# A change to a kernel

A Trainium2 kernel in Tile for eight cores. Each change is traced through the code before it is run; then its result is given, and at the end why.

## The inputs

From the reference program:

~~~python
kernel_name = 'mk_xattn_ffn_d1_seqx_r8_830582'
~~~

The reference program's inputs, by name, type and shape, before any split over the cores:

~~~text
x: bfloat16 [128, 64, 128]
ctx_1024: bfloat16 [128, 64, 128]
L0_xattn_Wq: bfloat16 [128, 128]
L0_xattn_bq: bfloat16 [128]
L0_xattn_Wk: bfloat16 [128, 128]
L0_xattn_bk: bfloat16 [128]
L0_xattn_Wv: bfloat16 [128, 128]
L0_xattn_bv: bfloat16 [128]
L0_xattn_Wo: bfloat16 [128, 128]
L0_xattn_bo: bfloat16 [128]
L0_ffn_weight: bfloat16 [128, 128]
L0_ffn_bias: bfloat16 [128]
L0_ffn_so_conv_w: bfloat16 [32, 4]
L0_ffn_so_conv_b: bfloat16 [32]
L0_ffn_so_gamma: bfloat16 [32]
L0_ffn_so_beta: bfloat16 [32]
L0_ffn_so_lin_w: bfloat16 [128, 32]
L0_ffn_so_lin_b: bfloat16 [128]
L0_ffn_si_conv_w: bfloat16 [32, 4]
L0_ffn_si_conv_b: bfloat16 [32]
L0_ffn_si_gamma: bfloat16 [32]
L0_ffn_si_beta: bfloat16 [32]
L0_ffn_si_lin_w: bfloat16 [128, 32]
L0_ffn_si_lin_b: bfloat16 [128]
~~~

## The kernel

This version passes the check below. Lines that stand in the diff are not repeated here, as marked.

~~~python
# ... lines 1 to 5 stand in the diff
ACTF = mybir.ActivationFunctionType
ALU = mybir.AluOpType
AX = mybir.AxisListType
EPS = 1e-5
NEG = -3.0e38
def input_shard_spec():
    return {
# ... lines 13 to 37 stand in the diff
        tc.sbuf_pool(name="work", bufs=3) as kp,
        tc.psum_pool(name="ps", bufs=2) as pp,
# ... lines 40 to 359 stand in the diff
~~~

## The check

Each version is built for the chip and then run in the instruction-level simulator with its race detector on. The run must end, and the outputs must be finite and agree with the reference within bounds. A version can fail by a data race, a semaphore race, a deadlock, NaN or inf, wrong values, a read of memory that it has not written, or a refusal by the build. The simulator fills memory that was never written with NaN and refuses most reads of bytes that still belong to an earlier tile. Tile gives a tile its slot at its first write; tiles of one tag take their slots in the order in which the code first writes them, while other ready work may be reordered; a deadlock over slots is found when the kernel is built.

## Change 1, to the kernel above

~~~diff
--- before.py
+++ after.py
@@ -1,5 +1,5 @@
+import ml_dtypes
 import numpy as np
-import concourse.bass as bass
 from concourse import mybir
 F32 = mybir.dt.float32
 BF16 = mybir.dt.bfloat16
@@ -13,25 +13,36 @@
         "x": (("core_a", "core_b", "hbm"), None, None),
         "ctx_1024": (("core_a", "core_b", "hbm"), None, None),
     }
-def _constants():
-    d = np.arange(128)
+def _const_bf16():
     ident = np.eye(128, dtype=np.float32)
-    m4 = (d[:, None] // 4 == np.arange(32)[None, :]).astype(np.float32)
-    mq = ((d[:, None] // 8) % 4 == np.arange(4)[None, :]).astype(np.float32)
-    fold = (d[:, None] % 64 == d[None, :] % 64).astype(np.float32)
-    sel = np.zeros((128, 2), np.float32)
-    for r in range(8):
-        for s in range(2):
-            sel[r * 2 + s, s] = 1.0 / 16.0
     ones_row = np.zeros((128, 128), np.float32)
     ones_row[0] = 1.0
-    return np.concatenate([ident, m4, mq, fold, sel, ones_row], axis=1)
+    return np.concatenate([ident, ones_row], axis=1).astype(ml_dtypes.bfloat16)
+def _const_f32():
+    d = np.arange(128)
+    mq = ((d[:, None] // 8) % 4 == np.arange(4)[None, :]).astype(np.float32)
+    mb = (d[:, None] // 64 == np.arange(2)[None, :]).astype(np.float32)
+    mbr = ((d[:, None] // 32) % 2 == np.arange(2)[None, :]).astype(np.float32)
+    m4 = (d[:, None] // 4 == np.arange(32)[None, :]).astype(np.float32)
+    return np.concatenate([mq, mb, mbr, m4], axis=1)
+def _const_late():
+    d = np.arange(128)
+    fold = (d[:, None] % 64 == d[None, :] % 64).astype(np.float32) / 16.0
+    ident = np.eye(128, dtype=np.float32)
+    one = np.ones((128, 128), np.float32)
+    epsr = np.tile(np.array([[0.0, EPS / 8.0]], np.float32), (128, 8))
+    return np.concatenate([fold, ident, one, epsr], axis=1)
 def kernel(tc, ins, outs):
     nc = tc.nc
     x, ctx, out = ins["x"], ins["ctx_1024"], outs[0]
     groups = [list(range(8))]
-    consts = nc.inline_tensor(_constants(), name="consts")
-    NCST = 128 + 32 + 4 + 128 + 2 + 128
+    d_cb = nc.inline_tensor(_const_bf16(), name="d_cb")
+    d_cf = nc.inline_tensor(_const_f32(), name="d_cf")
+    d_cl = nc.inline_tensor(_const_late(), name="d_cl")
+    PE = nc.tensor
+    isq = 1.0 / float(np.sqrt(np.float32(8.0)))
+    def row(n):
+        return ins[n].rearrange("(o d) -> o d", o=1)
     with (
         tc.sbuf_pool(name="w", bufs=1) as wp,
         tc.sbuf_pool(name="big", bufs=1) as bp,
@@ -40,320 +51,393 @@
     ):
         x_sb = bp.tile([128, 4, 2, 128], BF16, name="x_sb")
         c_sb = bp.tile([128, 8, 128], BF16, name="c_sb")
-        cst = wp.tile([128, NCST], F32, name="cst")
-        wqkvo = wp.tile([128, 4, 128], BF16, name="wqkvo")
+        cb = wp.tile([128, 256], BF16, name="cb")
+        cf = wp.tile([128, 40], F32, name="cf")
+        cl = wp.tile([128, 400], F32, name="cl")
+        wq = [wp.tile([128, 128], BF16, name="w_" + n) for n in "qkvo"]
         wff = wp.tile([128, 128], BF16, name="wff")
         lin = wp.tile([128, 2, 2, 32], BF16, name="lin")
-        rows = wp.tile([16, 128], BF16, name="rows")
-        linb = wp.tile([128, 256], BF16, name="linb")
-        bo_bc = wp.tile([128, 128], BF16, name="bo_bc")
-        fb_bc = wp.tile([128, 128], BF16, name="fb_bc")
-        xv = x.rearrange("(G b) (p tt) d -> G (b p) tt d", G=4, tt=2)
-        cv = ctx.rearrange("(T b) k d -> T (b k) d", b=2)
-        nc.sync.dma_start(out=x_sb[:, :, :, :], in_=xv.rearrange("G p tt d -> p G tt d"))
-        nc.scalar.dma_start(out=c_sb[:, :, :], in_=cv.rearrange("T p d -> p T d"))
-        nc.sync.dma_start(out=cst[:], in_=consts[:, :])
-        for i, n in enumerate(["Wq", "Wk", "Wv", "Wo"]):
-            eng = nc.sync if i % 2 == 0 else nc.scalar
-            eng.dma_start(out=wqkvo[:, i, :], in_=ins["L0_xattn_" + n][:, :])
-        nc.gpsimd.memset(rows[:], 0.0)
-        nc.gpsimd.memset(linb[:], 0.0)
+        rowsA = wp.tile([4, 128], BF16, name="rowsA")
+        rowsB = wp.tile([4, 128], BF16, name="rowsB")
+        lrow = wp.tile([1, 512], BF16, name="lrow")
+        xv = x.rearrange("(G b) (p tt) d -> G (b p) tt d", G=4, tt=2).rearrange("G p tt d -> p G tt d")
+        cv = ctx.rearrange("(T b) k d -> T (b k) d", b=2).rearrange("T p d -> p T d")
+        nc.sync.dma_start(out=x_sb[:, 0:2, :, :], in_=xv[:, 0:2, :, :])
+        nc.scalar.dma_start(out=c_sb[:, 0:4, :], in_=cv[:, 0:4, :])
+        nc.sync.dma_start(out=cb[:], in_=d_cb[:, :])
+        nc.scalar.dma_start(out=wq[1][:], in_=ins["L0_xattn_Wk"][:, :])
+        nc.sync.dma_start(out=wq[0][:], in_=ins["L0_xattn_Wq"][:, :])
+        nc.scalar.dma_start(out=wq[2][:], in_=ins["L0_xattn_Wv"][:, :])
+        nc.sync.dma_start(out=cf[:], in_=d_cf[:, :])
         g = nc.gpsimd
-        for i, n in enumerate(["L0_xattn_bq", "L0_xattn_bk", "L0_xattn_bv"]):
-            g.dma_start(out=rows[i : i + 1, :], in_=ins[n].rearrange("(o d) -> o d", o=1))
+        for i, n in enumerate(["bq", "bk", "bv"]):
+            g.dma_start(out=rowsA[i : i + 1, :], in_=row("L0_xattn_" + n))
+        nc.sync.dma_start(out=x_sb[:, 2:4, :, :], in_=xv[:, 2:4, :, :])
+        nc.sync.dma_start(out=c_sb[:, 4:8, :], in_=cv[:, 4:8, :])
+        nc.sync.dma_start(out=wq[3][:], in_=ins["L0_xattn_Wo"][:, :])
         for i, n in enumerate(["so", "si"]):
-            g.dma_start(
-                out=rows[3 + i : 4 + i, :],
-                in_=ins[f"L0_ffn_{n}_conv_w"].rearrange("(o g) f -> o (g f)", o=1),
-            )
-            for hf in range(2):
-                c0 = hf * 64 + i * 32
-                g.dma_start(out=rows[5:6, c0 : c0 + 32], in_=ins[f"L0_ffn_{n}_gamma"].rearrange("(o d) -> o d", o=1))
-                g.dma_start(out=rows[6:7, c0 : c0 + 32], in_=ins[f"L0_ffn_{n}_beta"].rearrange("(o d) -> o d", o=1))
-                g.dma_start(out=lin[:, hf, i, :], in_=ins[f"L0_ffn_{n}_lin_w"][:, :])
-            g.dma_start(out=linb[0:1, i * 128 : i * 128 + 128], in_=ins[f"L0_ffn_{n}_lin_b"].rearrange("(o d) -> o d", o=1))
+            g.dma_start(out=rowsB[0:1, i * 32 : i * 32 + 32], in_=row(f"L0_ffn_{n}_gamma"))
+            g.dma_start(out=rowsB[1:2, i * 32 : i * 32 + 32], in_=row(f"L0_ffn_{n}_beta"))
+            g.dma_start(out=rowsB[2 + i : 3 + i, :], in_=ins[f"L0_ffn_{n}_conv_w"].rearrange("(o g) f -> o (g f)", o=1))
+        nc.sync.dma_start(out=lrow[:, 384:512], in_=row("L0_xattn_bo"))
+        nc.sync.dma_start(out=cl[:], in_=d_cl[:, :])
         nc.sync.dma_start(out=wff[:], in_=ins["L0_ffn_weight"][:, :])
-        nc.sync.dma_start(out=bo_bc[:], in_=ins["L0_xattn_bo"].rearrange("(o d) -> o d", o=1).broadcast_to([128, 128]))
-        nc.sync.dma_start(out=fb_bc[:], in_=ins["L0_ffn_bias"].rearrange("(o d) -> o d", o=1).broadcast_to([128, 128]))
-        c_id, c_m4, c_mq, c_fold, c_sel, c_ones = (
-            cst[:, 0:128], cst[:, 128:160], cst[:, 160:164], cst[:, 164:292], cst[0:16, 292:294], cst[:, 294:422]
-        )
-        nc.scalar.preload_act_table_set("natural_log_exp_and_others")
-        ident = wp.tile([128, 128], BF16, name="ident")
-        nc.vector.tensor_copy(ident[:], c_id)
-        ones_row = wp.tile([128, 128], BF16, name="ones_row")
-        nc.vector.tensor_copy(ones_row[:], c_ones)
-        wT_ps = pp.tile([128, 4, 128], BF16, name="wT_ps", tag="mm")
-        for i in range(3):
-            nc.tensor.transpose(wT_ps[:, i, :], wqkvo[:, i, :], ident[:])
-        wo_perm = wp.tile([128, 2, 8, 8], BF16, name="wo_perm")
-        nc.gpsimd.tensor_copy(wo_perm[:], wqkvo[:, 3, :].rearrange("o (hp h2 e) -> o h2 hp e", hp=8, h2=2))
-        nc.tensor.transpose(wT_ps[:, 3, :], wo_perm[:].rearrange("o a b c -> o (a b c)"), ident[:])
+        for i, n in enumerate(["so", "si"]):
+            nc.sync.dma_start(out=lin[:, 0, i, :], in_=ins[f"L0_ffn_{n}_lin_w"][:, :])
+            nc.sync.dma_start(out=lrow[:, i * 128 : i * 128 + 128], in_=row(f"L0_ffn_{n}_lin_b"))
+        nc.sync.dma_start(out=lrow[:, 256:384], in_=row("L0_ffn_bias"))
+        ident, ones1 = cb[:, 0:128], cb[0:1, 128:256]
+        c_mq, c_mb, c_mbr, c_m4 = cf[:, 0:4], cf[:, 4:6], cf[:, 6:8], cf[:, 8:40]
+        c_fold, c_idf, c_one1, c_eps = cl[:, 0:128], cl[:, 128:256], cl[0:1, 256:384], cl[0:1, 384:400]
+        nc.scalar.preload_act_table(ACTF.Sqrt)
+        warm = wp.tile([128, 128], BF16, name="warm")
+        nc.vector.memset(warm[:], 0.0)
+        wm_ps = pp.tile([128, 128], F32, name="wm_ps", tag="av", bufs=1)
+        for i in range(30):
+            PE.matmul(wm_ps[:], warm[:], warm[:], start=True, stop=True)
+        epsc = wp.tile([128, 1], F32, name="epsc")
+        nc.vector.memset(epsc[:], EPS)
+        half = wp.tile([128, 2], F32, name="half")
+        nc.vector.memset(half[:], -0.5)
+        st1 = bp.tile([128, 8, 6], F32, name="st1")
+        mv1 = bp.tile([128, 8, 2], F32, name="mv1")
+        rs1 = bp.tile([128, 8], F32, name="rs1")
+        nb1 = bp.tile([128, 8], F32, name="nb1")
+        xn1 = bp.tile([128, 8, 128], BF16, name="xn1")
+        x8 = x_sb[:].rearrange("p a b d -> p (a b) d")
+        def ln1_stats(hf):
+            s = slice(hf * 4, hf * 4 + 4)
+            for i in range(hf * 4, hf * 4 + 4):
+                nc.vector.bn_stats(st1[:, i, :], x8[:, i, :])
+            for i in range(hf * 4, hf * 4 + 4):
+                nc.vector.bn_aggr(mv1[:, i, :], st1[:, i, :])
+            nc.scalar.activation(rs1[:, s], mv1[:, s, 1], ACTF.Sqrt, bias=epsc[:])
+            nc.vector.reciprocal(rs1[:, s], rs1[:, s])
+            nc.vector.scalar_tensor_tensor(nb1[:, s], mv1[:, s, 0], -1.0, rs1[:, s], ALU.mult, ALU.mult)
+        def ln1_apply(hf):
+            for i in range(hf * 4, hf * 4 + 4):
+                if i % 2 == 0:
+                    nc.vector.tensor_scalar(
+                        xn1[:, i, :], x8[:, i, :], mv1[:, i, 0:1], rs1[:, i : i + 1], ALU.subtract, ALU.mult)
+                else:
+                    nc.scalar.activation(
+                        xn1[:, i, :], x8[:, i, :], ACTF.Identity, bias=nb1[:, i : i + 1], scale=rs1[:, i : i + 1])
         wT = wp.tile([128, 4, 128], BF16, name="wT")
-        nc.vector.tensor_copy(wT[:], wT_ps[:])
-        vt_ps = pp.tile([128, 16], BF16, name="vt_ps", tag="mm")
-        nc.tensor.transpose(vt_ps[:], rows[:], ident[0:16, 0:16])
-        cols = wp.tile([128, 16], F32, name="cols")
-        nc.vector.tensor_copy(cols[:], vt_ps[:])
-        lt_ps = pp.tile([128, 128], BF16, name="lt_ps", tag="mm")
-        nc.tensor.transpose(lt_ps[:], lin[:].rearrange("c a b g -> c (a b g)"), ident[:])
-        LIN = wp.tile([128, 2, 256], BF16, name="LIN")
-        nc.gpsimd.memset(LIN[:], 0.0)
-        for hf in range(2):
-            for br in range(2):
-                p0 = hf * 64 + br * 32
-                nc.vector.tensor_copy(LIN[p0 : p0 + 32, hf, br * 128 : br * 128 + 128], lt_ps[p0 : p0 + 32, :])
-        cmat = wp.tile([128, 2, 32], BF16, name="cmat")
-        for br in range(2):
-            nc.vector.tensor_scalar(cmat[:, br, :], c_m4, cols[:, 3 + br : 4 + br], None, ALU.mult)
-        bvp = wp.tile([128, 2, 8, 8], BF16, name="bvp")
-        bv_b = wp.tile([128, 128], BF16, name="bv_b")
-        wov_ps = pp.tile([128, 128], F32, name="wov_ps", tag="mm")
-        woT = wp.tile([128, 128], BF16, name="woT")
-        woT_ps = pp.tile([128, 128], BF16, name="woT_ps", tag="mm")
-        nc.tensor.transpose(woT_ps[:], wqkvo[:, 3, :], ident[:])
-        nc.vector.tensor_copy(woT[:], woT_ps[:])
-        nc.gpsimd.memset(bv_b[:], 1.0)
-        nc.gpsimd.tensor_scalar(bv_b[:], bv_b[:], cols[:, 2:3], None, ALU.mult)
-        nc.tensor.matmul(wov_ps[:], bv_b[:], woT[:], start=True, stop=True)
-        bo2 = wp.tile([128, 128], F32, name="bo2")
-        nc.vector.tensor_add(bo2[:], wov_ps[:], bo_bc[:])
+        def wtr(i):
+            t = pp.tile([128, 128], BF16, name="wT_ps", tag="mm")
+            PE.transpose(t[:], wq[i][:], ident)
+            nc.vector.tensor_copy(wT[:, i, :], t[:])
         ctxT = bp.tile([128, 8, 128], BF16, name="ctxT")
-        for hf in range(2):
+        kT = bp.tile([128, 1024], BF16, name="kT")
+        vall = bp.tile([128, 8, 16, 2, 9], BF16, name="vall")
+        for b2 in range(2):
+            nc.gpsimd.tensor_copy(
+                vall[:, :, :, b2, 8].rearrange("p a b -> p (a b)"), c_mb[:, b2 : b2 + 1].broadcast_to([128, 128]))
+        def ctx_tr(hf):
             t_ps = pp.tile([128, 4, 128], BF16, name="t_ps", tag="mm")
             for i in range(4):
-                nc.tensor.transpose(t_ps[:, i, :], c_sb[:, hf * 4 + i, :], ident[:])
-            nc.scalar.copy(ctxT[:, hf * 4 : hf * 4 + 4, :], t_ps[:])
-        kT = bp.tile([128, 1024], BF16, name="kT")
-        vall = bp.tile([128, 8, 16, 2, 9], BF16, name="vall")
-        nc.gpsimd.memset(vall[:].rearrange("p a b c d -> p (a b c d)"), 0.0)
-        for b2 in range(2):
-            nc.gpsimd.memset(vall[b2 * 64 : b2 * 64 + 64, :, :, b2, 8:9], 1.0)
-        for hf in range(2):
-            k_ps = pp.tile([128, 512], F32, name="k_ps", tag="mm")
-            nc.tensor.matmul(k_ps[:], wT[:, 1, :], ctxT[:, hf * 4 : hf * 4 + 4, :], start=True, stop=True)
-            nc.vector.tensor_scalar(kT[:, hf * 512 : hf * 512 + 512], k_ps[:], cols[:, 1:2], None, ALU.add)
-        for hf in range(2):
-            v_ps = pp.tile([128, 4, 128], F32, name="v_ps", tag="mm")
+                PE.transpose(t_ps[:, i, :], c_sb[:, hf * 4 + i, :], ident)
+            nc.vector.tensor_copy(ctxT[:, hf * 4 : hf * 4 + 4, :], t_ps[:])
+        def k_proj(hf):
+            k_ps = pp.tile([128, 512], F32, name="k_ps", tag="sc")
+            PE.matmul(k_ps[:], wT[:, 1, :], ctxT[:, hf * 4 : hf * 4 + 4, :], start=True, stop=True)
+            nc.scalar.activation(kT[:, hf * 512 : hf * 512 + 512], k_ps[:], ACTF.Identity, bias=colsA[:, 1:2])
+        def v_proj(hf):
+            v_ps = pp.tile([128, 4, 128], F32, name="v_ps", tag="sc")
             for i in range(4):
-                nc.tensor.matmul(v_ps[:, i, :], ctxT[:, hf * 4 + i, :], wT[:, 2, :], start=True, stop=True)
+                PE.matmul(v_ps[:, i, :], ctxT[:, hf * 4 + i, :], wT[:, 2, :], start=True, stop=True)
             for b2 in range(2):
-                ps = slice(b2 * 64, b2 * 64 + 64)
-                nc.vector.tensor_copy(
-                    vall[ps, hf * 4 : hf * 4 + 4, :, b2, 0:8],
-                    v_ps[ps, :, :].rearrange("p t (h e) -> p t h e", e=8),
-                )
-        def layernorm(src, dst, ntile, nm):
-            st = kp.tile([128, ntile, 6], F32, name="st_" + nm, tag="st")
-            mv = kp.tile([128, ntile, 2], F32, name="mv_" + nm, tag="mv")
-            rs = kp.tile([128, ntile], F32, name="rs_" + nm, tag="rs")
-            for i in range(ntile):
-                nc.vector.bn_stats(st[:, i, :], src(i))
-            for i in range(ntile):
-                nc.vector.bn_aggr(mv[:, i, :], st[:, i, :])
-            nc.vector.tensor_scalar(rs[:], mv[:, :, 1], EPS, None, ALU.add)
-            nc.scalar.activation(rs[:], rs[:], ACTF.Ln)
-            nc.scalar.activation(rs[:], rs[:], ACTF.Exp, scale=-0.5)
-            for i in range(ntile):
-                nc.vector.tensor_scalar(dst(i), src(i), mv[:, i, 0:1], rs[:, i : i + 1], ALU.subtract, ALU.mult)
-        xn1 = bp.tile([128, 4, 2, 128], BF16, name="xn1")
-        xnT = bp.tile([128, 4, 128, 2], BF16, name="xnT")
+                nc.scalar.activation(
+                    vall[:, hf * 4 : hf * 4 + 4, :, b2, 0:8],
+                    v_ps[:].rearrange("p t (h e) -> p t h e", e=8), ACTF.Copy, scale=c_mb[:, b2 : b2 + 1])
+        xnT = bp.tile([128, 8, 128], BF16, name="xnT")
         qT = bp.tile([128, 1024], BF16, name="qT")
         qbd = bp.tile([128, 4, 1024], BF16, name="qbd")
-        xb = bp.tile([128, 4, 2, 128], F32, name="xb")
-        for hf in range(2):
-            layernorm(
-                lambda i: x_sb[:, hf * 2 + i // 2, i % 2, :],
-                lambda i: xn1[:, hf * 2 + i // 2, i % 2, :],
-                4, "ln1",
-            )
-            t_ps = pp.tile([128, 2, 2, 128], BF16, name="xt_ps", tag="mm")
+        def q_proj(hf):
+            t_ps = pp.tile([128, 4, 128], BF16, name="xt_ps", tag="mm")
             for i in range(4):
-                nc.tensor.transpose(t_ps[:, i // 2, i % 2, :], xn1[:, hf * 2 + i // 2, i % 2, :], ident[:])
-            nc.scalar.copy(xnT[:, hf * 2 : hf * 2 + 2, :, :].rearrange("d g p t -> d g t p"), t_ps[:])
-            q_ps = pp.tile([128, 512], F32, name="q_ps", tag="mm")
-            nc.tensor.matmul(
-                q_ps[:], wT[:, 0, :], xnT[:, hf * 2 : hf * 2 + 2, :, :].rearrange("d g p t -> d (g p t)"),
-                start=True, stop=True,
-            )
+                PE.transpose(t_ps[:, i, :], xn1[:, hf * 4 + i, :], ident)
+            nc.vector.tensor_copy(xnT[:, hf * 4 : hf * 4 + 4, :], t_ps[:])
+            q_ps = pp.tile([128, 512], F32, name="q_ps", tag="sc")
+            for G2 in range(2):
+                PE.matmul(
+                    q_ps[:, G2 * 256 : G2 * 256 + 256], wT[:, 0, :],
+                    xnT[:, hf * 4 + G2 * 2 : hf * 4 + G2 * 2 + 2, :].rearrange("d t p -> d p t"),
+                    start=True, stop=True)
             cs = slice(hf * 512, hf * 512 + 512)
-            nc.vector.tensor_scalar(qT[:, cs], q_ps[:], cols[:, 0:1], None, ALU.add)
+            nc.scalar.activation(qT[:, cs], q_ps[:], ACTF.Identity, bias=colsA[:, 0:1])
             for j in range(4):
                 nc.vector.tensor_scalar(qbd[:, j, cs], qT[:, cs], c_mq[:, j : j + 1], None, ALU.mult)
-        for G in range(4):
-            nc.gpsimd.tensor_tensor(
-                xb[:, G, :, :], x_sb[:, G, :, :], bo2[:].unsqueeze(1).broadcast_to([128, 2, 128]), ALU.add
-            )
-        oT = bp.tile([128, 4, 128, 2], BF16, name="oT")
+        colsA = wp.tile([128, 4], F32, name="colsA")
+        ln1_stats(0)
+        wtr(1)
+        ctx_tr(0)
+        wtr(0)
+        ca_ps = pp.tile([128, 4], BF16, name="ca_ps", tag="mm")
+        PE.transpose(ca_ps[:], rowsA[:], ident[0:4, 0:4])
+        nc.vector.tensor_copy(colsA[:], ca_ps[:])
+        ln1_apply(0)
+        k_proj(0)
+        q_proj(0)
+        wtr(2)
+        ln1_stats(1)
+        nc.scalar.preload_act_table(ACTF.Exp)
+        oT = bp.tile([128, 4, 256], BF16, name="oT")
         x1 = bp.tile([128, 4, 2, 128], F32, name="x1")
-        xn2 = bp.tile([128, 4, 2, 128], BF16, name="xn2")
+        fx = bp.tile([128, 4, 2, 2, 128], BF16, name="fx")
         xn2T = bp.tile([128, 4, 2, 128], BF16, name="xn2T")
-        x1b = bp.tile([128, 4, 2, 128], F32, name="x1b")
         xc_ps = pp.tile([128, 512], F32, name="xc_ps", tag="xc", bufs=1)
         bst = bp.tile([128, 2, 6], F32, name="bst")
-        isq = 1.0 / float(np.sqrt(np.float32(8.0)))
-        for G in range(4):
-            av = pp.tile([128, 2, 2, 8, 9], F32, name="av", tag="av", bufs=1)
-            for gp in range(2):
-                sc = pp.tile([128, 2, 512], F32, name="sc", tag="sc")
-                for gi in range(2):
-                    gq = gp * 2 + gi
-                    pr = slice(gq * 32, gq * 32 + 32)
-                    for T2 in range(2):
-                        for b2 in range(2):
-                            c0 = G * 256 + T2 * 128 + b2 * 64
-                            nc.tensor.matmul(
-                                sc[b2 * 64 : b2 * 64 + 64, gi, T2 * 256 : T2 * 256 + 256],
-                                kT[pr, c0 : c0 + 64],
-                                qbd[pr, :, c0 : c0 + 64],
-                                start=True, stop=True,
-                                tile_position=(gq * 32, b2 * 64),
-                            )
-                pt = kp.tile([128, 2, 2, 4, 64], BF16, name="pt", tag="pt")
-                nc.scalar.activation(
-                    pt[:].rearrange("p a b c d -> p (a b c d)"), sc[:].rearrange("p a b -> p (a b)"), ACTF.Exp, scale=isq
-                )
-                for gi in range(2):
-                    for T2 in range(2):
-                        for j in range(4):
-                            h = (gp * 2 + gi) * 4 + j
-                            h2, hp = h % 2, h // 2
-                            nc.tensor.matmul(
-                                av[h2 * 64 : h2 * 64 + 64, T2, :, hp, :],
-                                pt[:, gi, T2, j, :],
-                                vall[:, G * 2 + T2, h, :, :],
-                                start=True, stop=True,
-                                tile_position=(0, h2 * 64),
-                            )
+        cmat = wp.tile([128, 2, 32], BF16, name="cmat")
+        S = {}
+        def scores(G, gp):
+            sc = pp.tile([128, 2, 512], F32, name="sc", tag="sc")
+            for gi in range(2):
+                gq = gp + 2 * gi
+                pr = slice(gq * 32, gq * 32 + 32)
+                for T2 in range(2):
+                    for b2 in range(2):
+                        c0 = G * 256 + T2 * 128 + b2 * 64
+                        PE.matmul(
+                            sc[b2 * 64 : b2 * 64 + 64, gi, T2 * 256 : T2 * 256 + 256],
+                            kT[pr, c0 : c0 + 64], qbd[pr, :, c0 : c0 + 64],
+                            start=True, stop=True, tile_position=(gq * 32, b2 * 64))
+            pt = kp.tile([128, 2, 2, 4, 64], BF16, name="pt", tag="pt")
+            nc.scalar.activation(
+                pt[:].rearrange("p a b c d -> p (a b c d)"), sc[:].rearrange("p a b -> p (a b)"), ACTF.Exp, scale=isq)
+            S["pt", G, gp] = pt
+        def avmm(G, gp):
+            if gp == 0:
+                S["av", G] = pp.tile([128, 2, 2, 8, 9], F32, name="av", tag="av", bufs=1)
+            av, pt = S["av", G], S["pt", G, gp]
+            for T2 in range(2):
+                for j in range(4):
+                    for gi in range(2):
+                        h = (gp + 2 * gi) * 4 + j
+                        PE.matmul(
+                            av[gi * 64 : gi * 64 + 64, T2, :, gp * 4 + j, :], pt[:, gi, T2, j, :],
+                            vall[:, G * 2 + T2, h, :, :], start=True, stop=True, tile_position=(0, gi * 64))
+        def post1(G):
+            av = S["av", G]
             rl = kp.tile([128, 32], F32, name="rl", tag="rl")
             o = kp.tile([128, 2, 2, 8, 8], BF16, name="o", tag="o")
             avv = av[:].rearrange("p a b c e -> p (a b c) e")
             nc.vector.reciprocal(rl[:], avv[:, :, 8])
             nc.vector.tensor_tensor(
                 o[:].rearrange("p a b c e -> p (a b c) e"), avv[:, :, 0:8],
-                rl[:].unsqueeze(2).broadcast_to([128, 32, 8]), ALU.mult,
-            )
+                rl[:].unsqueeze(2).broadcast_to([128, 32, 8]), ALU.mult)
+            wo_ps = pp.tile([128, 2, 128], F32, name="wo_ps", tag="mm")
+            S["wo", G] = wo_ps
             oT_ps = pp.tile([128, 256], F32, name="oT_ps", tag="mm")
             for T2 in range(2):
                 for b2 in range(2):
                     for h2 in range(2):
                         c0 = T2 * 128 + b2 * 64
-                        nc.tensor.matmul(
+                        PE.matmul(
                             oT_ps[h2 * 64 : h2 * 64 + 64, c0 : c0 + 64],
-                            o[:, T2, b2, :, :].rearrange("p a b -> p (a b)"),
-                            ident[:, h2 * 64 : h2 * 64 + 64],
-                            start=True, stop=True,
-                            tile_position=(0, h2 * 64),
-                        )
-            nc.vector.tensor_copy(oT[:, G, :, :], oT_ps[:].rearrange("p (a b) -> p a b", b=2))
-            wo_ps = pp.tile([128, 2, 128], F32, name="wo_ps", tag="mm")
+                            o[:, T2, b2, :, :].rearrange("p a b -> p (a b)"), ident[:, h2 * 64 : h2 * 64 + 64],
+                            start=True, stop=True, tile_position=(0, h2 * 64))
+            nc.vector.tensor_scalar(oT[:, G, :], oT_ps[:], colsA[:, 2:3], None, ALU.add)
             for tt in range(2):
-                nc.tensor.matmul(wo_ps[:, tt, :], oT[:, G, :, tt], wT[:, 3, :], start=True, stop=True)
-            nc.vector.tensor_add(x1[:, G, :, :], wo_ps[:], xb[:, G, :, :])
-            layernorm(lambda i: x1[:, G, i, :], lambda i: xn2[:, G, i, :], 2, "ln2")
+                PE.matmul(wo_ps[:, tt, :], ident, x_sb[:, G, tt, :], start=True, stop=False)
+                PE.matmul(wo_ps[:, tt, :], ones1, lrow[:, 384:512], start=False, stop=False)
+                PE.matmul(
+                    wo_ps[:, tt, :], oT[:, G, :].rearrange("p (a b) -> p a b", b=2)[:, :, tt], wT[:, 3, :],
+                    start=False, stop=True)
+        def post2(G):
+            wo_ps = S["wo", G]
+            st = kp.tile([128, 2, 6], F32, name="st2", tag="st2")
+            mv = kp.tile([128, 2, 2], F32, name="mv2", tag="mv2")
+            ve = kp.tile([128, 2], F32, name="ve2", tag="ve2")
+            rs = kp.tile([128, 2], F32, name="rs2", tag="rs2")
+            nb = kp.tile([128, 2], F32, name="nb2", tag="nb2")
+            for i in range(2):
+                nc.vector.bn_stats(st[:, i, :], wo_ps[:, i, :])
+            for i in range(2):
+                nc.vector.bn_aggr(mv[:, i, :], st[:, i, :])
+            nc.vector.tensor_scalar(ve[:], mv[:, :, 1], EPS, None, ALU.add)
+            nc.gpsimd.tensor_tensor(rs[:], ve[:], half[:], ALU.pow)
+            nc.vector.scalar_tensor_tensor(nb[:], mv[:, :, 0], -1.0, rs[:], ALU.mult, ALU.mult)
+            for i in range(2):
+                nc.scalar.activation(
+                    fx[:, G, i, 1, :], wo_ps[:, i, :], ACTF.Identity, bias=nb[:, i : i + 1], scale=rs[:, i : i + 1])
+            nc.scalar.copy(x1[:, G, :, :], wo_ps[:])
+        def post3(G):
             t_ps = pp.tile([128, 2, 128], BF16, name="x2t_ps", tag="mm")
             for tt in range(2):
-                nc.tensor.transpose(t_ps[:, tt, :], xn2[:, G, tt, :], ident[:])
+                PE.transpose(t_ps[:, tt, :], fx[:, G, tt, 1, :], ident)
             nc.vector.tensor_copy(xn2T[:, G, :, :], t_ps[:])
             hf = G // 2
             hs = slice(hf * 64, hf * 64 + 64)
             cs = slice((G % 2) * 256, (G % 2) * 256 + 256)
-            nc.tensor.matmul(
+            PE.matmul(
                 xc_ps[hs, cs], cmat[:].rearrange("p a b -> p (a b)"), xn2T[:, G, :, :].rearrange("p a b -> p (a b)"),
-                start=True, stop=True, tile_position=(0, hf * 64),
-            )
+                start=True, stop=True, tile_position=(0, hf * 64))
             nc.vector.bn_stats(bst[hs, G % 2, :], xc_ps[hs, cs])
-            nc.gpsimd.tensor_tensor(
-                x1b[:, G, :, :], x1[:, G, :, :], fb_bc[:].unsqueeze(1).broadcast_to([128, 2, 128]), ALU.add
-            )
+        scores(0, 0)
+        ln1_apply(1)
+        v_proj(0)
+        scores(0, 1)
+        q_proj(1)
+        ctx_tr(1)
+        wtr(3)
+        avmm(0, 0)
+        k_proj(1)
+        scores(1, 0)
+        avmm(0, 1)
+        v_proj(1)
+        scores(1, 1)
+        post1(0)
+        nc.vector.tensor_copy(rowsB[0:2, 64:128], rowsB[0:2, 0:64])
+        cb_ps = pp.tile([128, 4], BF16, name="cb_ps", tag="mm")
+        PE.transpose(cb_ps[:], rowsB[:], ident[0:4, 0:4])
+        colsB = wp.tile([128, 4], F32, name="colsB")
+        nc.vector.tensor_copy(colsB[:], cb_ps[:])
+        for br in range(2):
+            nc.vector.tensor_scalar(cmat[:, br, :], c_m4, colsB[:, 2 + br : 3 + br], None, ALU.mult)
+        avmm(1, 0)
+        post2(0)
+        scores(2, 0)
+        avmm(1, 1)
+        post1(1)
+        scores(2, 1)
+        post3(0)
+        post2(1)
+        avmm(2, 0)
+        scores(3, 0)
+        avmm(2, 1)
+        post1(2)
+        scores(3, 1)
+        post3(1)
+        post2(2)
+        avmm(3, 0)
+        avmm(3, 1)
+        post1(3)
+        post3(2)
+        post2(3)
+        post3(3)
         bmv = kp.tile([128, 2], F32, name="bmv", tag="bmv")
         nc.vector.bn_aggr(bmv[:], bst[:].rearrange("p a b -> p (a b)"))
-        pay = kp.tile([128, 2], F32, name="pay", tag="pay")
-        nc.vector.tensor_copy(pay[:, 0:1], bmv[:, 0:1])
+        pay = wp.tile([128, 2], F32, name="pay")
+        nc.scalar.mul(pay[:, 0:1], bmv[:, 0:1], -1.0)
         nc.vector.scalar_tensor_tensor(pay[:, 1:2], bmv[:, 0:1], bmv[:, 0:1], bmv[:, 1:2], ALU.mult, ALU.add)
-        f_ps = pp.tile([2, 128], F32, name="f_ps", tag="mm")
-        nc.tensor.matmul(f_ps[:], pay[:], c_fold, start=True, stop=True)
-        mine = kp.tile([2, 128], F32, name="mine", tag="mine")
-        nc.vector.tensor_copy(mine[:], f_ps[:])
-        every = kp.tile([16, 128], F32, name="every", tag="every")
+        every = wp.tile([128, 8, 2], F32, name="every")
         with tc.collective(replica_groups=groups, shared_outs=[every[:]], sems=1) as cc:
             (recv,) = cc.sems
-            inc = cc.remote_dma_broadcast_einops(every[:], mine[:], remote_sem=recv, repeat="R p f -> S (R p) f")
+            inc = cc.remote_dma_broadcast_einops(every[:], pay[:], remote_sem=recv, repeat="R p f -> S p R f")
             cc.wait_inc(recv, inc, acquire=[every[:]])
-        full = bp.tile([128, 4, 2, 128], F32, name="full")
+        nc.scalar.preload_act_table(ACTF.Gelu)
         for G in range(4):
             fu_ps = pp.tile([128, 2, 128], F32, name="fu_ps", tag="mm")
             for tt in range(2):
-                nc.tensor.matmul(fu_ps[:, tt, :], xn2T[:, G, tt, :], wff[:], start=True, stop=True)
-            nc.scalar.copy(full[:, G, :, :], fu_ps[:])
-        nc.scalar.preload_act_table(ACTF.Gelu)
-        s_ps = pp.tile([128, 2], F32, name="s_ps", tag="mm")
-        nc.tensor.matmul(s_ps[:], every[:], c_sel, start=True, stop=True)
+                PE.matmul(fu_ps[:, tt, :], xn2T[:, G, tt, :], wff[:], start=True, stop=True)
+            if G % 2 == 0:
+                nc.scalar.copy(fx[:, G, :, 0, :], fu_ps[:])
+            else:
+                nc.vector.tensor_copy(fx[:, G, :, 0, :], fu_ps[:])
+        nc.gpsimd.tensor_copy(lin[:, 1, :, :], lin[:, 0, :, :])
+        lt_ps = pp.tile([128, 128], BF16, name="lt_ps", tag="mm")
+        PE.transpose(lt_ps[:], lin[:].rearrange("c a b g -> c (a b g)"), ident)
+        LIN = wp.tile([128, 2, 128], BF16, name="LIN")
+        for br in range(2):
+            nc.vector.tensor_scalar(LIN[:, br, :], lt_ps[:], c_mbr[:, br : br + 1], None, ALU.mult)
+        s_ps = pp.tile([128, 8, 2], F32, name="s_ps", tag="av", bufs=1)
+        s2 = s_ps[:].rearrange("p a b -> p (a b)")
+        PE.matmul(s2, c_one1, c_eps, start=True, stop=False)
+        PE.matmul(s2, c_fold, every[:].rearrange("p a b -> p (a b)"), start=False, stop=True)
         sm = kp.tile([128, 2], F32, name="sm", tag="sm")
-        nc.vector.tensor_copy(sm[:], s_ps[:])
+        nc.vector.tensor_reduce(sm[:], s_ps[:].rearrange("p r s -> p s r"), axis=AX.X, op=ALU.add)
         vv = kp.tile([128, 1], F32, name="vv", tag="vv")
         nc.vector.scalar_tensor_tensor(vv[:], sm[:, 0:1], sm[:, 0:1], sm[:, 1:2], ALU.mult, ALU.subtract)
-        nc.vector.tensor_scalar(vv[:], vv[:], -1.0, 0.0, ALU.mult, ALU.max)
-        nc.vector.tensor_scalar(vv[:], vv[:], EPS, None, ALU.add)
-        half = wp.tile([128, 1], F32, name="half")
-        nc.gpsimd.memset(half[:], -0.5)
+        nc.vector.tensor_scalar(vv[:], vv[:], -1.0, EPS, ALU.mult, ALU.max)
         rstd = kp.tile([128, 1], F32, name="rstd", tag="rstd")
-        nc.gpsimd.tensor_tensor(rstd[:], vv[:], half[:], ALU.pow)
+        nc.gpsimd.tensor_tensor(rstd[:], vv[:], half[:, 0:1], ALU.pow)
         scl = kp.tile([128, 1], F32, name="scl", tag="scl")
-        nc.vector.tensor_tensor(scl[:], rstd[:], cols[:, 5:6], ALU.mult)
+        nc.vector.tensor_tensor(scl[:], rstd[:], colsB[:, 0:1], ALU.mult)
         shf = kp.tile([128, 1], F32, name="shf", tag="shf")
-        nc.vector.tensor_tensor(shf[:], sm[:, 0:1], scl[:], ALU.mult)
-        nc.vector.tensor_tensor(shf[:], cols[:, 6:7], shf[:], ALU.subtract)
+        nc.vector.scalar_tensor_tensor(shf[:], scl[:], sm[:, 0:1], colsB[:, 1:2], ALU.mult, ALU.add)
         xa = bp.tile([128, 512], BF16, name="xa")
-        nc.scalar.activation(xa[:], xc_ps[:], ACTF.Gelu, bias=shf[:], scale=scl[:])
+        for cs in (slice(0, 128), slice(128, 512)):
+            nc.scalar.activation(xa[:, cs], xc_ps[:, cs], ACTF.Gelu, bias=shf[:], scale=scl[:])
         y = bp.tile([128, 4, 2, 128], BF16, name="y")
         gath = bp.tile([128, 4, 8, 256], BF16, name="gath")
         ov = out.rearrange("(R G b) (p t) d -> G (b p) R (t d)", R=8, G=4, t=2)
-        for G in range(4):
-            lg = pp.tile([128, 2, 256], F32, name="lg", tag="sc")
-            hf = G // 2
-            for tt in range(2):
-                c0 = (G % 2) * 256 + tt * 128
-                nc.tensor.matmul(lg[:, tt, :], xa[:, c0 : c0 + 128], LIN[:, hf, :], start=True, stop=False)
-                nc.tensor.matmul(lg[:, tt, :], ones_row[:], linb[:], start=False, stop=True)
-            for tt in range(2):
-                mx = kp.tile([128, 2, 32], F32, name="mx", tag="mx")
-                nm = kp.tile([128, 2], F32, name="nm", tag="nm")
-                ll = kp.tile([128, 2], F32, name="ll", tag="ll")
-                e = kp.tile([128, 2, 128], F32, name="e", tag="e")
-                for br in range(2):
-                    src = lg[:, tt, br * 128 : br * 128 + 128]
-                    wk = kp.tile([128, 128], F32, name="wk", tag="wk", bufs=4)
-                    nc.vector.max(mx[:, br, 0:8], src)
-                    nc.gpsimd.tensor_scalar(nm[:, br : br + 1], mx[:, br, 0:1], -1.0, None, ALU.mult)
-                    nc.scalar.activation(e[:, br, :], src, ACTF.Exp, bias=nm[:, br : br + 1], accum_out=ll[:, br : br + 1])
-                    nc.vector.match_replace(wk[:], mx[:, br, 0:8], src, NEG)
-                    for r in range(1, 4):
-                        nc.vector.max(mx[:, br, r * 8 : r * 8 + 8], wk[:])
-                        if r < 3:
-                            nc.vector.match_replace(wk[:], mx[:, br, r * 8 : r * 8 + 8], wk[:], NEG)
-                nc.vector.reciprocal(ll[:], ll[:])
-                ef = kp.tile([128, 2, 128], F32, name="ef", tag="ef")
-                nc.gpsimd.tensor_tensor(ef[:, 0, :], e[:, 0, :], full[:, G, tt, :], ALU.mult)
-                nc.gpsimd.tensor_tensor(ef[:, 1, :], e[:, 1, :], xn2[:, G, tt, :], ALU.mult)
-                ob = kp.tile([128, 128], F32, name="ob", tag="ob")
-                xs = kp.tile([128, 128], BF16, name="xs", tag="xs")
-                nc.vector.scalar_tensor_tensor(
-                    xs[:], lg[:, tt, 128:256], mx[:, 1, 31:32], ef[:, 1, :], ALU.is_ge, ALU.mult)
-                nc.vector.scalar_tensor_tensor(
-                    ob[:], lg[:, tt, 0:128], mx[:, 0, 31:32], ef[:, 0, :], ALU.is_ge, ALU.mult)
-                xt_ps = pp.tile([128, 128], BF16, name="xst_ps", tag="mm")
-                nc.tensor.transpose(xt_ps[:], xs[:], ident[:])
-                xsT = kp.tile([128, 128], BF16, name="xsT", tag="xsT")
-                nc.scalar.copy(xsT[:], xt_ps[:])
-                in_ps = pp.tile([128, 128], F32, name="in_ps", tag="mm")
-                nc.tensor.matmul(in_ps[:], xsT[:], wff[:], start=True, stop=True)
-                t2 = kp.tile([128, 128], F32, name="t2", tag="t2")
-                nc.vector.scalar_tensor_tensor(t2[:], ob[:], ll[:, 0:1], x1b[:, G, tt, :], ALU.mult, ALU.add)
-                nc.vector.scalar_tensor_tensor(y[:, G, tt, :], in_ps[:], ll[:, 1:2], t2[:], ALU.mult, ALU.add)
-            with tc.collective(replica_groups=groups, shared_outs=[gath[:, G, :, :]], sems=1) as cc:
-                (recv,) = cc.sems
-                inc = cc.remote_dma_broadcast_einops(
-                    gath[:, G, :, :], y[:, G, :, :].rearrange("p a b -> p (a b)"), remote_sem=recv, repeat="R p f -> S p R f")
-                cc.wait_inc(recv, inc, acquire=[gath[:, G, :, :]])
-            nc.sync.dma_start(out=ov[G], in_=gath[:, G, :, :])
+        lgs = bp.tile([128, 8, 2, 128], F32, name="lgs")
+        def logits(t):
+            hf = t // 4
+            c0 = (t % 4) * 128
+            lg = pp.tile([128, 256], F32, name="lg", tag="sc")
+            PE.matmul(lg[:], ones1, lrow[:, 0:256], start=True, stop=False)
+            PE.matmul(
+                lg[:], xa[hf * 64 : hf * 64 + 64, c0 : c0 + 128],
+                LIN[hf * 64 : hf * 64 + 64, :, :].rearrange("p a b -> p (a b)"),
+                start=False, stop=True, tile_position=(hf * 64, 0))
+            dst = lgs[:, t, :, :].rearrange("p a b -> p (a b)")
+            if t == 0:
+                nc.vector.tensor_copy(dst, lg[:])
+            else:
+                nc.scalar.copy(dst, lg[:])
+        def topk(t, last):
+            G, tt = t // 2, t % 2
+            mx = kp.tile([128, 2, 32], F32, name="mx", tag="mx")
+            nm = kp.tile([128, 2], F32, name="nm", tag="nm")
+            ll = kp.tile([128, 2], F32, name="ll", tag="ll")
+            rl = kp.tile([128, 2], F32, name="rl2", tag="rl2")
+            e = kp.tile([128, 2, 128], F32, name="e", tag="e")
+            wk = [kp.tile([128, 128], F32, name="wk", tag="wk", bufs=6) for _ in range(2)]
+            for r in range(4):
+                for br in (1, 0):
+                    src = lgs[:, t, br, :] if r == 0 else wk[br][:]
+                    nc.vector.max(mx[:, br, r * 8 : r * 8 + 8], src)
+                if r == 0:
+                    nc.vector.tensor_scalar(nm[:], mx[:, :, 0], -1.0, None, ALU.mult)
+                    for br in (1, 0):
+                        nc.scalar.activation(
+                            e[:, br, :], lgs[:, t, br, :], ACTF.Exp, bias=nm[:, br : br + 1],
+                            accum_out=ll[:, br : br + 1])
+                if r == 2:
+                    nc.vector.reciprocal(rl[:], ll[:])
+                    for br in (1, 0):
+                        nc.scalar.mul(e[:, br, :], e[:, br, :], rl[:, br : br + 1])
+                    ef = kp.tile([128, 2, 128], F32, name="ef", tag="ef")
+                    nc.gpsimd.tensor_tensor(ef[:], e[:], fx[:, G, tt, :, :], ALU.mult)
+                if r < 3:
+                    for br in (1, 0):
+                        src = lgs[:, t, br, :] if r == 0 else wk[br][:]
+                        nc.vector.match_replace(wk[br][:], mx[:, br, r * 8 : r * 8 + 8], src, NEG)
+            gm = kp.tile([128, 2, 128], BF16, name="gm", tag="gm")
+            if last:
+                for br in (1, 0):
+                    nc.vector.scalar_tensor_tensor(
+                        gm[:, br, :], lgs[:, t, br, :], mx[:, br, 31:32], ef[:, br, :], ALU.is_ge, ALU.mult)
+            else:
+                mk = kp.tile([128, 2, 128], F32, name="mk", tag="mk")
+                for br in (1, 0):
+                    nc.gpsimd.tensor_scalar(mk[:, br, :], lgs[:, t, br, :], mx[:, br, 31:32], None, ALU.is_ge)
+                nc.gpsimd.tensor_tensor(gm[:], mk[:], ef[:], ALU.mult)
+            y_ps = pp.tile([128, 128], F32, name="y_ps", tag="mm")
+            xt_ps = pp.tile([128, 128], BF16, name="xst_ps", tag="mm")
+            PE.matmul(y_ps[:], c_idf, x1[:, G, tt, :], start=True, stop=False)
+            PE.matmul(y_ps[:], ones1, lrow[:, 256:384], start=False, stop=False)
+            PE.transpose(xt_ps[:], gm[:, 1, :], ident)
+            PE.matmul(y_ps[:], ident, gm[:, 0, :], start=False, stop=False)
+            xsT = kp.tile([128, 128], BF16, name="xsT", tag="xsT")
+            nc.scalar.copy(xsT[:], xt_ps[:])
+            PE.matmul(y_ps[:], xsT[:], wff[:], start=False, stop=True)
+            nc.scalar.copy(y[:, G, tt, :], y_ps[:])
+        order = list(range(8))
+        logits(0)
+        logits(1)
+        for n, t in enumerate(order):
+            if n + 2 < 8:
+                logits(order[n + 2])
+            topk(t, n >= 7)
+            if t % 2 == 1:
+                G = t // 2
+                with tc.collective(replica_groups=groups, shared_outs=[gath[:, G, :, :]], sems=1) as cc:
+                    (recv,) = cc.sems
+                    inc = cc.remote_dma_broadcast_einops(
+                        gath[:, G, :, :], y[:, G, :, :].rearrange("p a b -> p (a b)"), remote_sem=recv,
+                        repeat="R p f -> S p R f")
+                    cc.wait_inc(recv, inc, acquire=[gath[:, G, :, :]])
+                nc.sync.dma_start(out=ov[G], in_=gath[:, G, :, :])
~~~

### Trace

1. The hunks, in order.
- Imports: `ml_dtypes` comes in, `bass` goes out.
- Constants: one table becomes three. `cb` is [128,256] bf16, `cf` is [128,40] F32 and `cl` is [128,400] F32.
- Loads: `wq` becomes four tiles. `rows` (16 rows) becomes `rowsA` and `rowsB` (4 rows each). `lrow` is [1,512]. The memsets of `rows` and `linb` go.
- Start: 30 warm-up matmuls under tag `av`, and tiles `epsc` and `half`.
- LN1, K, V and Q become helpers over tags `mm` and `sc`. `colsA` comes from a transpose of `rowsA`.
- Attention becomes `scores`, `avmm`, `post1`, `post2` and `post3` in a hand-written interleaving.
- Statistics: `pay` is broadcast into `every` [128,8,2], and `s_ps` uses tag `av`.
- Tail: `logits`, `topk`, accumulation in `y_ps`, and the gathers.

2. Constants. `_const_bf16` gives 128+128 = 256 columns. `_const_f32` gives 4+2+2+32 = 40. `_const_late` tiles a (1,2) row by (128,8) into (128,16), so 128+128+128+16 = 400. The slices `cl[0:1, 256:384]` and `cl[0:1, 384:400]` match, and `cf[:, 8:40]` is the 32-wide `m4`. These shapes agree.

3. PSUM space. `mm` has two buffers of at most 2 KiB, so 2 banks. `sc` is [128,2,512] F32 = 4 KiB, times two buffers = 4 banks. `av` is 288×4 = 1152 bytes, 1 bank. `xc` is 2 KiB, 1 bank. The total is exactly 8 banks, which fits.

4. Can the `mm` slots deadlock? In `post1(0)`, `wo_ps` is named first but `oT_ps` is written first, so `oT_ps` takes one slot and `wo_ps` the other. `oT_ps` is freed by the `tensor_scalar` into `oT`, and `cb_ps` takes that slot. `post2(0)` is the last reader of `wo_ps`, and it comes before `post1(1)`. In the middle, `post1(2)` holds `wo_ps` while `post3(1)` needs one slot, which `oT_ps` has left. At the end, `post1(3)`, `post3(2)`, `post2(3)` and `post3(3)` repeat that pattern. In `topk`, `y_ps` and `xt_ps` fill two slots, and `xt_ps` needs only `gm`, so both drain. No cycle.

5. Do the two groups in `wo_ps` damage each other? Both lie in one bank. The `start=True` of tt=1 clears the bits of the whole bank, as the Trainium skill's PSUM page states, but tt=0 has closed with `stop=True` in code order by then. Same-bank matmuls of one tile keep queue order under Tile, and matmuls complete in issue order. tt=0's data stays, so the sums hold.

6. Statistics arithmetic. `pay[:,0]` is minus the mean and `pay[:,1]` is mean²+var. `c_fold` carries 1/16 over two halves and eight cores. Summing `s_ps` over r gives -mean, and E2 + 8·EPS/8. Then `vv` = mean² − E2 − EPS, and times −1 it is var+EPS, floored at EPS. `shf` = scl·(−mean)+beta. This agrees with the old formula.

7. First writers of the new tiles. `lin[:, 0]` comes by DMA and `lin[:, 1]` by the gpsimd copy before the transpose. `lrow` is written in 0:128, 128:256, 256:384 and 384:512, so completely. `vall` column 8 comes from `c_mb`, and columns 0:8 from scaled copies over all partitions. `rowsB` rows 0 and 1 get columns 0:64 by DMA and 64:128 by the `tensor_copy`. Rows 2 and 3 each get a full 128-wide row. All of `rowsB[:]` is therefore written before its transpose.

8. `rowsA` under the same test. The tile is `wp.tile([4, 128], BF16, name="rowsA")`. The only writes are `for i, n in enumerate(["bq", "bk", "bv"])` with `rowsA[i : i + 1, :]`: i=0 writes row 0, i=1 row 1, i=2 row 2. The reader is `PE.transpose(ca_ps[:], rowsA[:], ident[0:4, 0:4])`, which takes partitions 0 to 3. Who writes row 3? The old tile had `nc.gpsimd.memset(rows[:], 0.0)`, and the diff removes it. The new memsets cover only `warm`, `epsc` and `half`. No line writes `rowsA[3:4, :]`.

9. Does the later use spare it? Only `colsA` columns 0, 1 and 2 are used afterwards, yet the transpose reads all four rows as its contraction, and `tensor_copy(colsA[:], ca_ps[:])` reads column 3 as well. The 128 bf16 elements of row 3, 256 bytes, hold the NaN fill. The Trainium skill's tensor-engine page describes a PE transpose as `in.T @ identity`. As arithmetic, NaN times 0 would also spoil columns 0 to 2, hence `kT` and `qT`. As a pass-through, column 3 alone is NaN. Either way the read of unwritten bytes occurs on every core and every schedule.

10. Remaining places, briefly. In `logits`, for t ≥ 4, the bias matmul uses row 0 and the second uses rows 64 to 127 of the array in the same `lg` bank. The Trainium skill's PSUM page warns that different row tiles must not access a bank at once. Whether the K=1 matmul's tile counts as distinct is not shown, so a collision is possible there, much later in the run. The gathers keep their old form, with a `wait_inc` before each output DMA.

11. Weighing. The row-3 read is certain and comes near the start, in the `colsA` transpose, before any scores. The row-tile question in `logits` is only possible and comes later. The forecast is a read of never-written memory. NaN spreading from it is the second reading of the same fault.

Verdict before the run: it reads memory that it has not written, or goes out of bounds (chance of passing: 8 in 100).

### Result

The version produced NaN or inf.

~~~text
concourse.bass_interp.WorkerFailure: Worker process crashed during simulation: 1 (exit code 1), 2 (exit code 1), 3 (exit code 1), 4 (exit code 1), 5 (exit code 1), 7 (exit code 1), 8 (exit code 1)
Worker 1 raised bass_rust.NonfiniteError: ca_ps_223 has 128 nan elements, 25%
(The other workers' errors are in this exception's `raised`, and on stderr.)
~~~

## Trying a fix

Step 8 found it. `ca_ps` holds 128×4 = 512 elements; the 128 NaN, 25%, are column 3, transposed from unwritten `rowsA` row 3, so step 9's pass-through reading holds. The removed `rows` memset set it off. A whole-tile memset restores it and keeps the transpose's even width.

~~~diff
--- before.py
+++ after.py
@@ -71,4 +71,5 @@
         nc.sync.dma_start(out=cf[:], in_=d_cf[:, :])
         g = nc.gpsimd
+        nc.vector.memset(rowsA[:], 0.0)
         for i, n in enumerate(["bq", "bk", "bv"]):
             g.dma_start(out=rowsA[i : i + 1, :], in_=row("L0_xattn_" + n))
~~~

The memset writes all four rows before the three bias DMAs, which Tile orders after it, so `ca_ps` becomes finite without more space or another semaphore in the code. `rowsB` and `lrow` are already fully written. The main risk is hidden later: in `logits`, t ≥ 4 mixes a row-0 bias matmul with rows 64 to 127 in one bank. The long hand-written schedule has also not run past this point. Chance of passing: 72 in 100.

The patched version passed the check.

The run confirms that the patched version stays finite and agrees with the reference; it was not run on a chip. The patch cures the fault, since row 3 is now written before the transpose reads it. The three bias DMAs now wait for the memset. The pass does not settle the row tiles in `logits` at t ≥ 4, where the code leaves a place to look at.

## Why change 1 failed

The deciding rule is the check's own: never-written memory holds NaN, and NaN that a transpose moves on from it is a fault once a later instruction such as `tensor_copy(colsA[:], ca_ps[:])` reads it, even where the result goes unused. Before the change, `nc.gpsimd.memset(rows[:], 0.0)` filled all 16 rows ahead of the DMAs, so the rows that no DMA reached were zero when the transpose read them.

On a chip, stale row 3 would likely reach only the unused column, so only the checker objects.

The trace in hindsight. The cause was reached: step 8 found the unwritten `rowsA[3:4, :]` and the removed memset, and step 9 named the transpose that reads it. The check reported it as NaN, the reading that step 11 put second, and not as a refused read.

Step 9 left two readings open. The run shows "column 3 alone is NaN"; spoiled `kT` and `qT` are not what the simulator gives.

Step 10's possible row-tile collision in `logits` rested on the extent of the K=1 matmul's row tile, which no printed line gives. Those lines stand unchanged in the patched version, which passed in the simulator; that does not settle the question for a chip.

To carry over. When a zeroed tile is replaced by a smaller one without its memset, count the rows that the remaining code writes against the rows that each later instruction, here a transpose, reads, even where the extra result is never used.
